# A change to a kernel

A Trainium2 kernel in Tile for eight cores. Each change is traced through the code before it is run; then its result is given, and at the end why.

## The inputs

From the reference program:

~~~python
kernel_name = 'mk_conv_preact_d2_conv_nchw32_r4_a6f6dc'
_drawn_inputs = setup_float32
def setup_float32(seed: int=0):
    np.random.seed(seed)
    _w = jnp.asarray
    def _rec_inputs():
        import jax
        import jax.numpy as jnp
        _gk = jax.random.key(0)
        x = -0.0003482 + 1 * jax.random.normal(jax.random.fold_in(_gk, 1), (16, 32, 48, 48), jnp.float32)
        return x
    x = _rec_inputs()
    def _L0_conv_setup():
        import jax, jax.numpy as jnp
        import numpy as np
        K = 9
        PAD = 4
        N_OUT, C_IN = (32, 32)
        def _gaussian_kernels(weight, k):
            sx, sy = (weight[..., 0], weight[..., 1])
            rad = weight[..., 2] / 180.0 * jnp.pi
            c, s = (jnp.cos(rad), jnp.sin(rad))
            sx2, sy2 = (sx * sx, sy * sy)
            a = c * c * sx2 + s * s * sy2
            b = c * s * (sx2 - sy2)
            d = s * s * sx2 + c * c * sy2
            det = a * d - b * b
            ia, ib, id_ = (d / det, -b / det, a / det)
            ax = jnp.arange(k, dtype=jnp.float32) - k // 2
            xx = ax[None, :]
            yy = ax[:, None]
            q = ia[..., None, None] * (xx * xx) + 2.0 * ib[..., None, None] * (xx * yy) + id_[..., None, None] * (yy * yy)
            ker = jnp.exp(-0.5 * q)
            return ker / jnp.sum(ker, axis=(-2, -1), keepdims=True)
        key = jax.random.key(0)
        k1, k2, k3, k4, k5 = jax.random.split(key, 5)
        x = jax.random.normal(k1, (16, C_IN, 48, 48), jnp.float32)
        sx = jax.random.uniform(k2, (N_OUT, C_IN), jnp.float32, 0.2, 4.0)
        sy = jax.random.uniform(k3, (N_OUT, C_IN), jnp.float32, 0.2, 4.0)
        th = jax.random.uniform(k4, (N_OUT, C_IN), jnp.float32, 0.0, 2.0 * np.pi)
        weight = jnp.stack([sx, sy, th], axis=-1)
        bias = jax.random.normal(k5, (N_OUT,), jnp.float32) * 0.01
        return {'x': x, 'weight': weight, 'bias': bias}
    _L0_conv_all = _L0_conv_setup()
    _L0_conv_in = {k: v for k, v in _L0_conv_all.items() if k in ('weight', 'bias')}
    del _L0_conv_all
    def _L1_conv_setup():
        import jax, jax.numpy as jnp
        import numpy as np
        key = jax.random.key(0)
        k1, k2 = jax.random.split(key)
        x = jax.random.normal(k1, (8, 32, 63, 63), dtype=jnp.float32)
        weight = jax.random.normal(k2, (32, 32, 5, 5), dtype=jnp.float32)
        return {'x': x, 'weight': weight}
    _L1_conv_all = _L1_conv_setup()
    _L1_conv_in = {k: v for k, v in _L1_conv_all.items() if k in ('weight',)}
    del _L1_conv_all
    return {'x': x, 'L0_conv_weight': _L0_conv_in['weight'], 'L0_conv_bias': _L0_conv_in['bias'], 'L1_conv_weight': _L1_conv_in['weight']}
def setup_float32(seed=0):
    import zlib
    import numpy as np
    out = dict(_drawn_inputs(seed))
    spreads = {}
    factors = {'L0_conv_bias': 8.0}
    for name, (base, spread) in spreads.items():
        noise = np.random.default_rng([zlib.crc32(name.encode()), seed]).standard_normal(out[name].shape)
        drawn = base * np.exp(spread * noise) if base else spread * noise
        out[name] = jnp.asarray(drawn.astype(out[name].dtype))
    for name, factor in factors.items():
        out[name] = (out[name] * factor).astype(out[name].dtype)
    return out
def setup_inputs():
    return {k: jnp.asarray(v).astype(jnp.bfloat16) for k, v in setup_float32(0).items()}
~~~

## The kernel

This version passes the check below.

~~~python
import math
import numpy as np
from concourse import bass, mybir
from concourse.libnrt import PhysicalAddress, get_dma_mask_from_physical, logical_to_physical_core_id
F32 = mybir.dt.float32
F32R = mybir.dt.float32r
BF = mybir.dt.bfloat16
U32 = mybir.dt.uint32
AF = mybir.ActivationFunctionType
ALU = mybir.AluOpType
EPS = 1e-5
MAGIC = 12582912.0
WARM0, WARM1 = 1, 5
PW = 52
C2_SHIFT = [(0, 0), (0, 1), (2, 0), (3, 0)]
C2_BASE = [(0, 3), (1, 2), (1, 0), (0, 1), (1, 4), (0, 0), (2, 3), (2, 1)]
def c2_taps():
    left = {(y, x) for y in range(5) for x in range(5)}
    plan = {}
    for g, (by, bx) in enumerate(C2_BASE):
        for q, (sy, sx) in enumerate(C2_SHIFT):
            t = (by + sy, bx + sx)
            plan[g, q] = t if t in left else None
            left.discard(t)
    assert not left
    return plan
def input_shard_spec():
    return {"x": (("core_a", "core_b", "hbm"), None, None, None)}
def tables():
    p = np.arange(128)
    q, c = p // 32, p % 32
    s = np.zeros((128, 32), np.float32)
    s[:, 0] = (q + 1.0) ** 2
    s[:, 1] = -(q + 1.0)
    for i in range(4):
        y = i + 1.0
        s[:, 4 + i] = y * y
        s[:, 8 + i] = y
        s[:, 12 + i] = -y
    for B in range(3):
        s[:, 16 + B] = (3.0 * B + q - 4) ** 2
    s[:, 19] = EPS
    s[:, 20] = EPS * 4608.0**2
    s[:, 21] = math.log(4608.0)
    same = c[:, None] == c[None, :]
    back = same & (q[:, None] == 3 - q[None, :])
    pair = (c[:, None] // 2) == (c[None, :] // 2)
    h = np.concatenate([same * 1.0, back * 1.0, pair * 1.0], axis=1).astype(np.float32)
    h = (h.view(np.uint32) >> 16).astype(np.uint16)
    g = pair / np.float32(4608.0)
    return np.concatenate([s, np.ascontiguousarray(h).view(np.float32), g.astype(np.float32)], axis=1)
def bc(ap, n, axis):
    ap = ap.unsqueeze(axis)
    shape = list(ap.shape)
    shape[axis] = n
    return ap.broadcast_to(shape)
def kernel(tc, ins, outs):
    nc = tc.nc
    x, w1, bias, w2 = ins["x"], ins["L0_conv_weight"], ins["L0_conv_bias"], ins["L1_conv_weight"]
    out = outs[0]
    v, a, pe, gp = nc.vector, nc.scalar, nc.tensor, nc.gpsimd
    ET = mybir.EngineType
    with tc.sbuf_pool(name="sb", bufs=1) as sp, tc.psum_pool(name="ps", bufs=1) as pp:
        T = sp.tile([128, 352], F32, name="T")
        twos = sp.tile([128, 128], BF, name="twos")
        W0 = sp.tile([128, 96], BF, name="W0")
        w2s = sp.tile([32, 800], BF, name="w2s")
        biasb = sp.tile([128, 1], BF, name="biasb")
        L = [sp.tile([128, 12, 48], BF, name=f"L{b}") for b in range(2)]
        R = [sp.tile([128, 2320], BF, name=f"R{b}") for b in range(2)]
        XH = [sp.tile([128, 57, PW], BF, name=f"XH{b}") for b in range(2)]
        XV = [sp.tile([128, 54, PW], BF, name=f"XV{b}") for b in range(2)]
        D0 = [sp.tile([128, 29, PW], BF, name=f"D0{b}") for b in range(2)]
        D2 = [sp.tile([128, 28, PW], BF, name=f"D2{b}") for b in range(2)]
        x1 = [sp.tile([128, 16, 52], BF, name=f"x1{b}") for b in range(2)]
        Q = [sp.tile([128, 55, 52], BF, name=f"Q{b}") for b in range(2)]
        GT = [sp.tile([128, 8, 6, 48], BF, name=f"GT{i}") for i in range(4)]
        Z = sp.tile([128, 288], BF, name="Z")
        biasf = sp.tile([128, 1], F32, name="biasf")
        junk = sp.tile([128, 576], BF, name="junk")
        junkv = sp.tile([128, 576], BF, name="junkv")
        wT = sp.tile([128, 3, 32], BF, name="wT")
        sq = sp.tile([128, 2, 32], F32, name="sq")
        uv = sp.tile([128, 2, 32], F32, name="uv")
        ang = sp.tile([128, 3, 32], F32, name="ang")
        sn = sp.tile([128, 2, 32], F32, name="sn")
        cf = sp.tile([128, 8, 32], F32, name="cf")
        CY = sp.tile([128, 4, 32], F32, name="CY")
        VV = sp.tile([128, 4, 32], F32, name="VV")
        OO = sp.tile([128, 8, 32], F32, name="OO")
        EH = sp.tile([128, 9, 32], F32, name="EH")
        EV = sp.tile([128, 3, 32], F32, name="EV")
        KH = sp.tile([128, 2, 9, 32], BF, name="KH")
        KB = sp.tile([128, 2, 4, 32], BF, name="KB")
        KV = sp.tile([128, 3, 32], BF, name="KV")
        WH = sp.tile([128, 2, 9, 32], BF, name="WH")
        WB = sp.tile([128, 2, 4, 32], BF, name="WB")
        WV = sp.tile([128, 3, 32], BF, name="WV")
        rk = sp.tile([128, 32], BF, name="rk")
        ident = sp.tile([128, 32], BF, name="ident")
        um = sp.tile([128, 288], F32, name="um")
        W2 = sp.tile([128, 8, 32], BF, name="W2")
        S2 = sp.tile([128, 32], BF, name="S2")
        mh = [sp.tile([128, 1], BF, name=f"mh{b}") for b in range(2)]
        hl = [sp.tile([128, 2, 1 + 3 * i], BF, name=f"hl{i}") for i in range(2)]
        S2t = sp.tile([128, 6, 32], F32, name="S2t")
        W2r = [sp.tile([128, 8, 32], BF, name=f"W2r{b}") for b in range(2)]
        mvA = [sp.tile([128, 12], F32, name=f"mvA{b}") for b in range(2)]
        mvB = [sp.tile([128, 12], F32, name=f"mvB{b}") for b in range(2)]
        uu = [sp.tile([128, 2, 288], F32, name=f"uu{b}") for b in range(2)]
        sumk = pp.tile([128, 96], F32, name="sumk")
        aux = pp.tile([128, 384], F32, name="aux")
        xs = [sumk[:, 32:96], aux[:, 320:384]]
        w2p = aux[:, 64:320].rearrange("p (g o) -> p g o", g=8)
        flat = lambda t: t.rearrange("p a b -> p (a b)")
        as3 = lambda t: t.rearrange("p (r w) -> p r w", w=48)
        S = T[:, 0:32]
        G = T[:, 224:352].bitcast(F32R)
        half = T[:, 32:224].bitcast(BF)
        ones, back, pairs = (half[:, 128 * i : 128 * i + 128] for i in range(3))
        tab = nc.inline_tensor(tables())
        def acc(name):
            return pp.tile([128, 288], F32, name=name, tag="acc", bufs=6)
        pm2 = [acc("m2_0"), None]
        def warm(n, first):
            for i in range(n):
                pe.matmul(pm2[0][:], lhsT=Z[:, 0:128], rhs=Z[:], start=first and i == 0, stop=False)
        def load_l(b):
            nc.sync.dma_start(out=flat(L[b][:]), in_=x[b].rearrange("c (g r) w -> g c (r w)", g=4))
        def load_r(b, q):
            nc.sync.dma_start(
                out=R[b][32 * q : 32 * q + 32, 4 - q : 2308 - q], in_=x[b].rearrange("c h w -> c (h w)")
            )
        def square_sum(mv, b):
            a.activation(junk[:], flat(L[b][:]), AF.Square, accum_out=mv[:, 1:2])
        def plain_mm(b):
            for i in range(9):
                pe.matmul(
                    xs[b],
                    lhsT=pairs,
                    rhs=flat(L[b][:])[:, 64 * i : 64 * i + 64],
                    start=i == 0,
                    stop=i == 8,
                )
        def stats_mm(mv, col, n):
            for i in range(n):
                pe.matmul(aux[:, col : col + 2], lhsT=G, rhs=mv[:, 2 * i : 2 * i + 2].bitcast(F32R), start=i == 0, stop=i == n - 1)
        def square_mm(mv, col):
            pe.matmul(aux[:, col : col + 2], lhsT=G, rhs=mv[:, 0:2].bitcast(F32R), start=True, stop=True)
        def tiny_mm(col, lhsT, rhs, start, stop):
            for g in range(4):
                pe.matmul(
                    aux[32 * g : 32 * g + 32, col : col + rhs.shape[1]], lhsT=lhsT[:, 32 * g : 32 * g + 32], rhs=rhs,
                    start=start, stop=stop, tile_position=(0, 32 * g),
                )
        def split(t, src, eng):
            n = src.shape[1]
            eng.tensor_copy(t[:, 0, 0:n], src)
            eng.tensor_tensor(t[:, 1, 0:n], src, t[:, 0, 0:n], op=ALU.subtract)
        def sums_mm(t, col, n):
            for k in range(2):
                tiny_mm(col, pairs, t[:, k, 0:n], k == 0, k == 1)
        def mean_x(b):
            v.tensor_scalar(
                junkv[:, 0:64], xs[b], 1.0 / 4608.0, 0.0,
                op0=ALU.mult, op1=ALU.add, accum_out=mvA[b][:, 4:5],
            )
        def negsq_x(b):
            mv = mvA[b]
            v.scalar_tensor_tensor(
                mv[:, 6:7], mv[:, 4:5], mv[:, 4:5], S[:, 19:20], op0=ALU.mult, op1=ALU.subtract, reverse1=True
            )
        def stats_dve(mv, col):
            m = aux[:, col : col + 1]
            v.scalar_tensor_tensor(mv[:, 6:7], m, m, S[:, 19:20], op0=ALU.mult, op1=ALU.subtract, reverse1=True)
            v.tensor_copy(mv[:, 4:5], m)
        def sums_dve(mv, col):
            v.tensor_copy(mv[:, 2:4], aux[:, col : col + 2])
            v.tensor_tensor(mv[:, 0:2], mv[:, 2:4], aux[:, col + 2 : col + 4], op=ALU.add)
            m = mv[:, 0:1]
            v.scalar_tensor_tensor(mv[:, 6:7], m, m, S[:, 20:21], op0=ALU.mult, op1=ALU.subtract, reverse1=True)
            v.tensor_scalar(mv[:, 4:5], m, 1.0 / 4608.0, None, op0=ALU.mult)
        def stats_ln(mv, col, scale=1.0):
            e2 = mv[:, 1:2] if col is None else aux[:, col + 1 : col + 2]
            a.activation(mv[:, 7:8], e2, AF.Ln, bias=mv[:, 6:7], scale=scale)
        def stats_exp(mv, over=0.0):
            a.activation(mv[:, 8:9], mv[:, 7:8], AF.Exp, scale=-0.5, bias=over)
        def stats_act(mv, col):
            stats_ln(mv, col)
            stats_exp(mv)
        def norm_shift(b):
            mv = mvA[b]
            v.scalar_tensor_tensor(mv[:, 9:10], mv[:, 4:5], -1.0, mv[:, 8:9], op0=ALU.mult, op1=ALU.mult)
        def norm_x(b, lo, hi, eng):
            mv = mvA[b]
            win = R[b][:]
            win = bass.AP(win.tensor, win.offset + 48 * lo, [list(win.ap[0]), [48, hi - lo], [1, 52]])
            dst = XH[b][:, 4 + lo : 4 + hi, 0:52]
            if eng is a:
                a.activation(dst, win, AF.Identity, scale=mv[:, 8:9], bias=mv[:, 9:10])
            elif eng is gp:
                eng.tensor_scalar(dst, win, mv[:, 8:9], mv[:, 9:10], op0=ALU.mult, op1=ALU.add)
            else:
                eng.tensor_scalar(dst, win, mv[:, 4:5], mv[:, 8:9], op0=ALU.subtract, op1=ALU.mult)
        def pad_cols(b, q, eng):
            f = flat(XH[b][32 * q : 32 * q + 32])
            s = 3 * PW + 52 - q
            d = f[:, s : s + 49 * PW].rearrange("p (i j) -> p i j", j=PW)[:, :, 0 : PW - 48]
            if eng is a:
                a.activation(d, Z[32 * q : 32 * q + 32, 0:196].rearrange("p (i j) -> p i j", j=4), AF.Copy)
            else:
                eng.memset(d, 0.0)
        def load_v(b, q):
            src = flat(XH[b][0:32])
            nc.sync.dma_start(
                out=flat(XV[b][32 * q : 32 * q + 32]), in_=src[:, PW * q + 4 : PW * q + 4 + 54 * PW]
            )
        def diff0(b, lo, hi, eng):
            eng.tensor_tensor(
                D0[b][:, lo:hi], XH[b][:, 2 * lo : 2 * hi : 2, :], XH[b][:, 2 * lo + 1 : 2 * hi + 1 : 2, :], op=ALU.subtract
            )
        def diff2(b):
            v.tensor_tensor(D2[b][:, 0:27], XH[b][:, 2:56:2, :], XH[b][:, 1:55:2, :], op=ALU.subtract)
        pos1 = {dy: (0 if dy == 4 else (dy - 4 if dy > 4 else 8 - dy)) for dy in range(9)}
        tap = lambda bb, dy: WH[:, bb, pos1[dy] if bb else pos1[8 - dy]]
        pair = [{1: 0, 0: 1, 2: 2, 3: 3}, {2: 0, 3: 1, 1: 2, 0: 3}]
        wb = lambda bb, k: WB[:, bb, pair[bb][k]] if k < 4 else tap(bb, 8)
        COL = (0, 5)
        def mm(ps, lhsT, src, row, step, per_g, col, first, last, kk=128):
            base = src[0:kk]
            for g in range(4):
                r0 = row + per_g * g
                pe.matmul(
                    ps[32 * g : 32 * g + 32, :],
                    lhsT=lhsT[0:kk],
                    rhs=bass.AP(base.tensor, base.offset + 52 * r0 + col, [list(base.ap[0]), [52 * step, 6], [1, 48]]),
                    start=first,
                    stop=last,
                    tile_position=(0, 32 * g),
                )
        def conv_m2(b, bb, lo=0, hi=5):
            if b and bb:
                pm2[b] = acc(f"m2_{b}")
            for k in range(lo, hi):
                n = k + 5 * (1 - bb)
                mm(pm2[b], wb(bb, k), XH[b], 2 * k + 1, 2, 12, COL[bb], b == 1 and n == 0, n == 9)
        def conv_h(b, p, ps, lo=0, hi=10):
            D = D2[b] if p else D0[b]
            for n, (bb, k) in enumerate([(bb, k) for bb in (0, 1) for k in range(5 - p)]):
                if lo <= n < hi:
                    mm(ps, tap(bb, 2 * k + p), D, k, 1, 6, COL[bb], n == 0, False)
        def conv_v(b, p, ps):
            for B in range(3):
                mm(ps, WV[:, B], XV[b], p + 3 * B, 2, 12, 0, False, B == 2, kk=96)
        def pre_evac(b):
            a.activation(um[:], pm2[b][:], AF.Identity, bias=mvA[b][:, 10:11])
        def pre_add(b, h):
            gp.tensor_tensor(as3(uu[b][:, h]), as3(um[:]), L[b][:, h:12:2, :], op=ALU.add)
        def evac1(b, h, ps):
            v.scalar_tensor_tensor(
                x1[b][:, 1 + h : 13 : 2, 1:49],
                as3(ps[:]), 0.0, as3(uu[b][:, h]), op0=ALU.add, op1=ALU.add,
                accum_out=mvB[b][:, 2 * h : 2 * h + 1],
            )
        def pads1(b, h, v):
            pads_cols(b, h, v)
            pads_rows(b, h, v)
        def pads_cols(b, h, v):
            t = x1[b][:, 1 + h : 13 : 2, :]
            v.tensor_copy(t[:, :, 0:52:51], t[:, :, 2:4])
            v.tensor_copy(t[:, :, 49:51], t[:, :, 47:45:-1])
        def pads_rows(b, h, v):
            if h == 0:
                v.tensor_copy(x1[b][96:128, 13, :], x1[b][96:128, 11, :])
                v.tensor_copy(x1[b][96:128, 15, :], x1[b][0:32, 3, :])
            else:
                v.tensor_copy(x1[b][0:32, 0, :], x1[b][0:32, 2, :])
                v.tensor_copy(x1[b][96:128, 14, :], x1[b][96:128, 10, :])
        def square1(b, h):
            a.activation(
                as3(junk[:, 0:288]), x1[b][:, 1 + h : 13 : 2, 1:49], AF.Square, accum_out=mvB[b][:, 2 * h + 1 : 2 * h + 2]
            )
        def spread(b, h, q, g, eng, cut=None):
            sy, sx = C2_SHIFT[q]
            lo, hi = (0 if g == 0 else 1), (16 if g == 3 else 13)
            step = 1
            if h is not None:
                lo, step = (1, 2) if h == 0 else ((0 if g == 0 else 2), 2)
            if cut is not None:
                lo, hi = (lo + 4, hi) if cut else (lo, lo + 3)
            r0 = 12 * g + 3 - sy
            d = Q[b][32 * q : 32 * q + 32, r0 + lo : r0 + hi : step, 0 : 52 - sx]
            s = x1[b][32 * g : 32 * g + 32, lo:hi:step, sx:52]
            if eng is a:
                a.activation(d, s, AF.Copy)
            elif eng is nc.sync:
                eng.dma_start(out=d, in_=s)
            else:
                eng.tensor_copy(d, s)
        def shift_copy(b, q, eng, rows=55):
            sy, sx = C2_SHIFT[q]
            o = sy * 52 + sx
            src, dst = flat(Q[b][0:32]), flat(Q[b][32 * q : 32 * q + 32])
            eng.dma_start(out=dst[:, 156 : rows * 52 - o], in_=src[:, 156 + o : rows * 52])
        def scale2(b):
            mv = mvB[b]
            v.tensor_scalar(W2r[b][:], W2[:], mv[:, 8:9], None, op0=ALU.mult)
        def shift2(b):
            mv = mvB[b]
            v.tensor_tensor(mh[b][:], mv[:, 4:5], mv[:, 8:9], op=ALU.mult)
        def const_mm(b):
            for g in range(4):
                pe.matmul(
                    aux[32 * g : 32 * g + 32, 20 + b : 21 + b], lhsT=S2[:], rhs=mh[b][:], start=True, stop=True, tile_position=(0, 32 * g)
                )
        def const_dve(b):
            v.scalar_tensor_tensor(
                mvB[b][:, 10:11], aux[:, 20 + b : 21 + b], -1.0, mvA[b][:, 4:5], op0=ALU.mult, op1=ALU.add
            )
        def conv2(b, h, mid=None, at=4, add=False):
            ps = acc(f"c2_{b}_{h}")
            if add:
                mm(ps, ident[:], Q[b], 6 * h + 4, 1, 12, 1, True, False)
            for g, (by, bx) in enumerate(C2_BASE):
                if mid and g == at:
                    mid()
                mm(ps, W2r[b][:, g], Q[b], by + 6 * h + 3, 1, 12, bx, g == 0 and not add, g == 7)
            return ps
        def conv2_tall(b, h, mid=None):
            ps = acc(f"c2_{b}_{h}")
            mm(ps, ident[:], Q[b], 24 * h + 4, 1, 6, 1, True, False)
            for g, (by, bx) in enumerate(C2_BASE):
                if mid and g == 3:
                    mid()
                mm(ps, W2r[b][:, g], Q[b], by + 24 * h + 3, 1, 6, bx, False, g == 7)
            return ps
        def evac2_tall(b, h, ps):
            v.tensor_scalar(GT[2 * b + h][:, 0], as3(ps[:]), mvB[b][:, 10:11], None, op0=ALU.add)
        def evac2(b, h, ps):
            v.scalar_tensor_tensor(
                GT[2 * b + h][:, 0], as3(ps[:]), mvB[b][:, 10:11], x1[b][:, 1 + 6 * h : 7 + 6 * h, 1:49],
                op0=ALU.add, op1=ALU.add,
            )
        group = [list(range(8))]
        with tc.collective(replica_groups=group, shared_outs=[t[:, 1:8] for t in GT], sems=6) as cc:
            with tc.manual_schedule(engines={ET.PE, ET.DVE, ET.Activation, ET.SP, ET.Pool}):
                a.preload_act_table(AF.Sin)
                v.memset(Z[:].bitcast(U32), 0)
                for b in range(2):
                    v.memset(R[b][:, 0:4].bitcast(U32), 0)
                    v.memset(R[b][:, 2304:2320].bitcast(U32), 0)
                nc.sync.dma_start(out=W0[:], in_=bass.AP(w1[:, :, :].tensor, 0, [[0, 4], [96, 32], [1, 96]]))
                load_l(0)
                nc.sync.dma_start(out=T[:], in_=tab[:, :])
                for q in range(4):
                    load_r(0, q)
                nc.sync.dma_start(out=w2s[:], in_=w2[:, :, :, :].rearrange("o c ky kx -> o (c ky kx)"))
                load_l(1)
                for q in range(4):
                    load_r(1, q)
                nc.sync.dma_start(out=biasb[:], in_=bass.AP(bias[:].tensor, 0, [[0, 4], [1, 32], [1, 1]]))
                def zero_rows(b):
                    f = flat(XH[b][:])
                    gp.memset(f[:, 0 : 4 * PW].bitcast(U32), 0)
                    gp.memset(f[:, 52 * PW : 57 * PW].bitcast(U32), 0)
                for b in range(2):
                    gp.memset(mvA[b][:, 0:1], 0.0)
                    zero_rows(b)
                    gp.memset(D0[b][:, 28, 0:2], 0.0)
                    gp.memset(D2[b][:, 27, 0:2], 0.0)
                    gp.memset(Q[b][96:128, 52, :], 0.0)
                    gp.memset(Q[b][32:64, :, 51:52], 0.0)
                gp.memset(ident[:], 0.0)
                gp.tensor_copy(ident[0:32, :], ones[0:32, 0:32])
                warm(WARM0, True)
                v.transpose(wT[:], W0[:].rearrange("p (c t) -> p t c", t=3))
                v.tensor_scalar(ang[:, 1], wT[:, 2], 1.0 / 180.0, MAGIC, op0=ALU.mult, op1=ALU.add)
                v.tensor_scalar(ang[:, 0], wT[:, 2], 1.0 / 180.0, None, op0=ALU.mult)
                v.scalar_tensor_tensor(sq[:], wT[:, 0:2], -2.0, wT[:, 0:2], op0=ALU.mult, op1=ALU.mult)
                v.scalar_tensor_tensor(ang[:, 2], ang[:, 1], MAGIC, ang[:, 0], op0=ALU.subtract, op1=ALU.subtract)
                v.reciprocal(uv[:], sq[:])
                a.activation(sn[:, 1], ang[:, 2], AF.Sin, scale=2 * math.pi * 0.9999999)
                a.activation(sn[:, 0], ang[:, 2], AF.Sin, scale=math.pi * 0.9999999)
                square_sum(mvA[0], 0)
                a.preload_act_table_set("natural_log_exp_and_others")
                d, w, A0, C0, dx = (cf[:, i] for i in range(5))
                v.tensor_tensor(cf[:, 5], sn[:, 0], sn[:, 0], op=ALU.mult)
                v.tensor_tensor(d, uv[:, 0], uv[:, 1], op=ALU.subtract)
                v.tensor_scalar(twos[:], ones, 2.0, None, op0=ALU.mult)
                v.tensor_tensor(w, cf[:, 5], d, op=ALU.mult)
                v.scalar_tensor_tensor(dx, d, S[:, 1:2], sn[:, 1], op0=ALU.mult, op1=ALU.mult)
                gp.tensor_tensor(OO[:], bc(dx, 8, 1), bc(S[:, 8:16], 32, 2), op=ALU.mult)
                plain_mm(0)
                square_mm(mvA[0], 0)
                v.tensor_tensor(C0, uv[:, 1], w, op=ALU.add)
                v.tensor_tensor(A0, uv[:, 0], w, op=ALU.subtract)
                mean_x(0)
                gp.tensor_scalar(EH[:, 0], A0, S[:, 0:1], None, op0=ALU.mult)
                gp.tensor_tensor(EV[:], bc(C0, 3, 1), bc(S[:, 16:19], 32, 2), op=ALU.mult)
                v.tensor_tensor(CY[:], bc(C0, 4, 1), bc(S[:, 4:8], 32, 2), op=ALU.mult)
                negsq_x(0)
                v.scalar_tensor_tensor(VV[:], bc(A0, 4, 1), S[:, 0:1], CY[:], op0=ALU.mult, op1=ALU.add)
                v.tensor_copy(junkv[:, 0:1], OO[:, 7, 31:32])
                v.tensor_tensor(
                    EH[:, 1:9].rearrange("p (s y) o -> p s y o", s=2), bc(VV[:], 2, 1),
                    OO[:].rearrange("p (s y) o -> p s y o", s=2), op=ALU.add,
                )
                stats_ln(mvA[0], 0)
                a.activation(junk[:, 0:1], EH[:, 0, 0:1], AF.Copy)
                stats_exp(mvA[0])
                a.activation(KH[:, 1], EH[:], AF.Exp)
                a.activation(KV[:], EV[:], AF.Exp)
                norm_shift(0)
                norm_x(0, 0, 34, v)
                norm_x(0, 34, 44, gp)
                norm_x(0, 44, 48, a)
                warm(WARM1, False)
                plan = c2_taps()
                w2v = w2s[:].rearrange("o (c t) -> o t c", t=25)
                def conv2_weights(lo, hi):
                    for g in range(lo, hi):
                        for q in range(4):
                            t = plan[g, q]
                            ky, kx = (4 - t[0], 4 - t[1]) if t else (0, 0)
                            pe.matmul(
                                w2p[32 * q : 32 * q + 32, g],
                                lhsT=w2v[:, ky * 5 + kx],
                                rhs=ones[0:32, 0:32] if t else Z[0:32, 0:32],
                                start=True,
                                stop=True,
                                tile_position=(0, 32 * q),
                            )
                conv2_weights(0, 5)
                warm(1, False)
                for y in range(9):
                    pe.matmul(sumk[:, 0:32], lhsT=twos[:], rhs=KH[:, 1, y], start=y == 0, stop=False)
                for B in range(3):
                    pe.matmul(sumk[:, 0:32], lhsT=ones[0:96], rhs=KV[0:96, B], start=False, stop=B == 2)
                mirror = acc("mirror")
                pe.matmul(mirror[:], lhsT=back, rhs=KH[:, 1].rearrange("p y o -> p (y o)"), start=True, stop=True)
                plain_mm(1)
                conv2_weights(5, 8)
                v.tensor_tensor(KB[:, 1, 0:2], KH[:, 1, 0:4:2], KH[:, 1, 1:4:2], op=ALU.add)
                v.tensor_tensor(KB[:, 1, 2:4], KH[:, 1, 5:9:2], KH[:, 1, 6:9:2], op=ALU.add)
                with nc.allow_low_precision(reason="the weights it scales are bf16"):
                    v.reciprocal(rk[:], sumk[:, 0:32])
                pad_cols(0, 0, v)
                v.tensor_tensor(WB[:, 1], KB[:, 1], bc(rk[:], 4, 1), op=ALU.mult)
                pad_cols(0, 2, v)
                v.tensor_tensor(WH[:, 1, 4], KH[:, 1, 4], rk[:], op=ALU.mult)
                pad_cols(0, 1, gp)
                pad_cols(0, 3, gp)
                for q in range(3):
                    load_v(0, q)
                a.activation(KH[:, 0], mirror[:].rearrange("p (y o) -> p y o", o=32), AF.Copy)
                square_sum(mvA[1], 1)
                v.tensor_tensor(KB[:, 0, 0:2], KH[:, 0, 1:5:2], KH[:, 0, 2:5:2], op=ALU.add)
                v.tensor_tensor(KB[:, 0, 2:4], KH[:, 0, 0:7:6], KH[:, 0, 5:8:2], op=ALU.add)
                v.tensor_tensor(WB[:, 0], KB[:, 0], bc(rk[:], 4, 1), op=ALU.mult)
                v.tensor_tensor(WH[:, 0, 8], KH[:, 0, 8], rk[:], op=ALU.mult)
                mean_x(1)
                gp.tensor_tensor(WH[:, 0, 0:8], KH[:, 0, 0:8], bc(rk[:], 8, 1), op=ALU.mult)
                conv_m2(0, 1)
                split(hl[0], mvA[1][:, 1:2], gp)
                gp.tensor_tensor(WH[:, 1, 0:4], KH[:, 1, 0:4], bc(rk[:], 4, 1), op=ALU.mult)
                gp.tensor_tensor(WH[:, 1, 5:9], KH[:, 1, 5:9], bc(rk[:], 4, 1), op=ALU.mult)
                gp.tensor_tensor(WV[:], KV[:], bc(rk[:], 3, 1), op=ALU.mult)
                conv_m2(0, 0, 0, 3)
                sums_mm(hl[0], 3, 1)
                conv_m2(0, 0, 3)
                a.activation(biasf[:], biasb[:], AF.Copy)
                a.activation(mvA[0][:, 10:11], mvA[0][:, 4:5], AF.Identity, scale=-1.0, bias=biasf[:])
                diff0(0, 0, 28, v)
                negsq_x(1)
                stats_ln(mvA[1], 2, 1.0 / 4608.0)
                stats_exp(mvA[1])
                p1 = [acc("m1_0"), None]
                p3 = [acc("m3_0"), None]
                conv_h(0, 0, p1[0])
                pre_evac(0)
                pre_add(0, 0)
                diff2(0)
                norm_shift(1)
                conv_h(0, 1, p3[0], 0, 4)
                norm_x(1, 0, 8, a)
                a.activation(W2[:], w2p, AF.Copy)
                norm_x(1, 8, 48, v)
                for q in range(4):
                    pad_cols(1, q, a if q % 2 else v)
                a.activation(mvA[1][:, 10:11], mvA[1][:, 4:5], AF.Identity, scale=-1.0, bias=biasf[:])
                pre_add(0, 1)
                gp.tensor_tensor(S2t[:, 0:4], W2[:, 0:4], W2[:, 4:8], op=ALU.add)
                for q in range(3):
                    load_v(1, q)
                conv_v(0, 0, p1[0])
                conv_h(0, 1, p3[0], 4)
                conv_v(0, 1, p3[0])
                evac1(0, 0, p1[0])
                diff0(1, 0, 18, v)
                square1(0, 0)
                pads1(0, 0, gp)
                for g in range(2, 4):
                    spread(0, 0, 0, g, gp)
                for g in range(2):
                    spread(0, 0, 0, g, a)
                evac1(0, 1, p3[0])
                square1(0, 1)
                diff0(1, 18, 28, v)
                pads_cols(0, 1, v)
                v.tensor_copy(hl[1][:, 0, 0:2], mvB[0][:, 0:2])
                spread(0, 1, 0, 2, a)
                spread(0, 1, 0, 1, v)
                pads_rows(0, 1, v)
                v.tensor_copy(hl[1][:, 0, 2:4], mvB[0][:, 2:4])
                spread(0, 1, 0, 0, v)
                spread(0, 1, 0, 3, v)
                v.tensor_tensor(hl[1][:, 1], mvB[0][:, 0:4], hl[1][:, 0], op=ALU.subtract)
                gp.tensor_tensor(S2t[:, 4:6], S2t[:, 0:2], S2t[:, 2:4], op=ALU.add)
                gp.tensor_tensor(S2[:], S2t[:, 4], S2t[:, 5], op=ALU.add)
                shift_copy(0, 2, nc.sync)
                conv_m2(1, 1)
                conv_m2(1, 0)
                pre_evac(1)
                pre_add(1, 0)
                shift_copy(0, 1, gp, 40)
                p1[1], p3[1] = acc("m1_1"), acc("m3_1")
                conv_h(1, 0, p1[1], 0, 7)
                sums_mm(hl[1], 8, 4)
                diff2(1)
                sums_dve(mvB[0], 8)
                conv_h(1, 0, p1[1], 7)
                conv_v(1, 0, p1[1])
                pre_add(1, 1)
                spread(0, None, 3, 3, v)
                spread(0, None, 1, 3, v)
                for g in range(2):
                    spread(0, None, 3, g, a)
                spread(0, None, 3, 2, a)
                stats_ln(mvB[0], None, 4608.0)
                stats_exp(mvB[0], S[:, 21:22])
                evac1(1, 0, p1[1])
                square1(1, 0)
                pads_cols(1, 0, v)
                shift2(0)
                scale2(0)
                pads_rows(1, 0, v)
                conv_h(1, 1, p3[1])
                conv_v(1, 1, p3[1])
                c00 = conv2(0, 0, mid=lambda: const_mm(0), at=2)
                blocks = [(q, g) for g in range(4) for q in range(4)]
                def copies(h, lo, hi, eng, cut=None):
                    for q, g in blocks[lo:hi]:
                        spread(1, h, q, g, eng, cut)
                copies(0, 4, 6, nc.sync)
                copies(0, 8, 9, nc.sync)
                copies(0, 12, 14, nc.sync)
                copies(0, 1, 3, a)
                copies(0, 6, 8, gp)
                copies(0, 11, 12, gp)
                copies(0, 0, 1, v)
                evac1(1, 1, p3[1])
                copies(0, 9, 10, v)
                square1(1, 1)
                copies(0, 3, 4, a)
                pads_cols(1, 1, v)
                const_dve(0)
                pads_rows(1, 1, v)
                copies(0, 10, 11, v)
                c01 = conv2(0, 1, mid=lambda: stats_mm(mvB[1], 6, 2), at=1, add=True)
                copies(1, 4, 8, gp)
                copies(1, 1, 2, a)
                evac2(0, 0, c00)
                stats_dve(mvB[1], 6)
                stats_act(mvB[1], 6)
                copies(1, 0, 1, v)
                copies(1, 2, 4, v)
                copies(1, 10, 12, v, 0)
                scale2(1)
                shift2(1)
                a.activation(GT[1][:, 0], as3(c01[:]), AF.Identity, bias=mvB[0][:, 10:11])
                copies(0, 14, 15, a)
                copies(1, 12, 13, gp)
                copies(1, 14, 15, gp)
                copies(1, 8, 10, v)
                copies(1, 10, 12, v, 1)
                copies(1, 13, 14, v)
                copies(1, 15, 16, v)
                copies(0, 15, 16, v)
                c10 = conv2_tall(1, 0, mid=lambda: const_mm(1))
                const_dve(1)
                c11 = conv2_tall(1, 1)
                evac2_tall(1, 0, c10)
                evac2_tall(1, 1, c11)
            for arm in tc.SwitchCoreId([ET.Pool, ET.SP, ET.Activation], n=128):
                rank = arm.logical % 8
                base = arm.logical - rank
                def phys(r):
                    return logical_to_physical_core_id(base + r, arm.node_id_4, trn_type="TRN2")
                if rank == 0:
                    cc.wait_entry_barrier(synchronizes=[t[:, 1:8] for t in GT])
                    first = get_dma_mask_from_physical(phys(1), phys(0)).bit_count()
                    total = sum(get_dma_mask_from_physical(phys(r), phys(0)).bit_count() for r in range(1, 8))
                    tall = ("(g h y)", "(h g y)")
                    def store_rank(i, r, eng):
                        b, h = i // 2, i % 2
                        eng.dma_start(
                            out=out[2 * r + b].rearrange(f"c {tall[b]} w -> h g c (y w)", g=4, h=2)[h],
                            in_=GT[i][:, r].rearrange("p y w -> p (y w)"),
                        )
                    def store(i):
                        b, h = i // 2, i % 2
                        lo = 1
                        if i < 2:
                            cc.wait_inc(cc.sems[4 + i], first, acquire=[GT[i][:, 1:2]])
                            store_rank(i, 1, gp)
                            lo = 2
                        cc.wait_inc(cc.sems[i], total - (first if i < 2 else 0), acquire=[GT[i][:, lo:8]])
                        rows = out[:, :, :, :].rearrange(f"(r b) c {tall[b]} w -> b h g c r (y w)", b=2, g=4, h=2)
                        for g in range(4):
                            (nc.sync, a, nc.sync, gp)[g].dma_start(
                                out=rows[b, h, g][:, lo:8],
                                in_=GT[i][32 * g : 32 * g + 32, lo:8].rearrange("p r y w -> p r (y w)"),
                            )
                    with tc.manual_schedule(engines={ET.Pool, ET.SP, ET.Activation}):
                        store_rank(0, 0, nc.sync)
                        store_rank(1, 0, a)
                        for i in range(4):
                            store(i)
                            if i < 2:
                                store_rank(i + 2, 0, (nc.sync, gp)[i])
                else:
                    pa = PhysicalAddress.from_phys(phys(0), node_id=arm.node_id_4)
                    for i in range(4):
                        cc.remote_dma(
                            GT[i][:, rank].rearrange("p y w -> p (y w)"),
                            GT[i][:, 0].rearrange("p y w -> p (y w)"),
                            remote_sem=cc.sems[4 + i if rank == 1 and i < 2 else i],
                            pid=pa.pnc,
                            routing_id=pa.rid,
                            dma_engine_mask=get_dma_mask_from_physical(phys(rank), phys(0)),
                        )
~~~

## The check

Each version is built for the chip and then run in the instruction-level simulator with its race detector on. The run must end, and the outputs must be finite and agree with the reference within bounds. A version can fail by a data race, a semaphore race, a deadlock, NaN or inf, wrong values, a read of memory that it has not written, or a refusal by the build. The simulator fills memory that was never written with NaN and refuses most reads of bytes that still belong to an earlier tile. Tile gives a tile its slot at its first write; tiles of one tag take their slots in the order in which the code first writes them, while other ready work may be reordered; a deadlock over slots is found when the kernel is built.

## Change 1, to the kernel above

~~~diff
--- before.py
+++ after.py
@@ -358,7 +358,6 @@
                 load_l(1)
                 for q in range(4):
                     load_r(1, q)
-                nc.sync.dma_start(out=biasb[:], in_=bass.AP(bias[:].tensor, 0, [[0, 4], [1, 32], [1, 1]]))
                 def zero_rows(b):
                     f = flat(XH[b][:])
                     gp.memset(f[:, 0 : 4 * PW].bitcast(U32), 0)
@@ -465,11 +464,10 @@
                 gp.tensor_tensor(WH[:, 1, 0:4], KH[:, 1, 0:4], bc(rk[:], 4, 1), op=ALU.mult)
                 gp.tensor_tensor(WH[:, 1, 5:9], KH[:, 1, 5:9], bc(rk[:], 4, 1), op=ALU.mult)
                 gp.tensor_tensor(WV[:], KV[:], bc(rk[:], 3, 1), op=ALU.mult)
+                gp.dma_start(out=biasb[:], in_=bass.AP(bias[:].tensor, 0, [[0, 4], [1, 32], [1, 1]]))
                 conv_m2(0, 0, 0, 3)
                 sums_mm(hl[0], 3, 1)
                 conv_m2(0, 0, 3)
-                a.activation(biasf[:], biasb[:], AF.Copy)
-                a.activation(mvA[0][:, 10:11], mvA[0][:, 4:5], AF.Identity, scale=-1.0, bias=biasf[:])
                 diff0(0, 0, 28, v)
                 negsq_x(1)
                 stats_ln(mvA[1], 2, 1.0 / 4608.0)
@@ -487,6 +485,8 @@
                 norm_x(1, 8, 48, v)
                 for q in range(4):
                     pad_cols(1, q, a if q % 2 else v)
+                a.activation(biasf[:], biasb[:], AF.Copy)
+                a.activation(mvA[0][:, 10:11], mvA[0][:, 4:5], AF.Identity, scale=-1.0, bias=biasf[:])
                 a.activation(mvA[1][:, 10:11], mvA[1][:, 4:5], AF.Identity, scale=-1.0, bias=biasf[:])
                 pre_add(0, 1)
                 gp.tensor_tensor(S2t[:, 0:4], W2[:, 0:4], W2[:, 4:8], op=ALU.add)
~~~

### Trace

1. The diff, in its order.
 - Hunk 1 removes the SP load of `biasb` ([128, 1] BF) that followed `load_r(1, q)`.
 - Hunk 2 adds the same load as `gp.dma_start`, after the Pool multiply into `WV`. It also removes two ACT instructions that stood before `diff0(0, 0, 28, v)`: the copy `biasb`→`biasf`, and the write of `mvA[0][:, 10:11]`.
 - Hunk 3 adds those two ACT instructions again after the `pad_cols(1, q, ...)` loop, just before the write of `mvA[1][:, 10:11]`.
 - No shape, pool tag, PSUM bank or collective semaphore changes.

2. Hunk 1: does a reader of `biasb` lose its writer? The only reader is `a.activation(biasf[:], biasb[:], AF.Copy)`, now in hunk 3. The only writer is the `gp.dma_start` of hunk 2, which stands earlier in program text. Tile therefore sees a read after a write and makes the wait. The other SP loads keep their order, and none touches `biasb`. This closes on the new DMA line.

3. Hunk 2, the new DMA: is it legal from Pool? Source `bias` is bf16 (`setup_inputs` casts everything) and the destination is BF, so there is no cast. The pattern `[[0, 4], [1, 32], [1, 1]]` covers 4·32·1 = 128 elements, and the destination has 128 partitions of one element. The source's zero step only repeats reads; each destination element is named once. The destination is SBUF, and the Trainium skill's DMA page allows plain transfers from the GpSimd queue. Its descriptors may be delayed by VectorE's use of the shared ports, which costs time only. Pool is in the engine set of the manual schedule. Neighbours on Pool are the `WV` multiply before and `pre_add(0, 0)` after; neither uses `biasb`. It closes as legal.

4. Hunk 2, the removed ACT pair: who reads what it wrote? `biasf` is read by the writes of `mvA[0][:, 10:11]` and `mvA[1][:, 10:11]`. In the new text the `biasf` copy stands immediately before both, so `biasf` itself is in order.
 Column 10 of `mvA[b]` is read by `pre_evac(b)`: `a.activation(um[:], pm2[b][:], AF.Identity, bias=mvA[b][:, 10:11])`. The question is whether both calls come after their writes.

5. The order of ACT work around the move, as printed:
 - `stats_ln(mvA[1], 2, 1.0 / 4608.0)`, `stats_exp(mvA[1])`;
 - `pre_evac(0)`, after `conv_h(0, 0, p1[0])`;
 - `norm_x(1, 0, 8, a)` and the copy of `w2p` into `W2`;
 - `pad_cols(1, 1, a)` and `pad_cols(1, 3, a)`;
 - the copy into `biasf`, then `mvA[0][:, 10:11]`, then `mvA[1][:, 10:11]`.
 So for b = 0 the read precedes the write. For b = 1, `pre_evac(1)` stands much later, after `conv_m2(1, 0)`, and is served.

6. Does another line write `mvA[0]` column 10 earlier?
 - `gp.memset(mvA[b][:, 0:1], 0.0)` covers column 0.
 - `square_sum` writes column 1, `mean_x` 4, `negsq_x` 6.
 - `stats_ln` writes 7, `stats_exp` 8, `norm_shift` 9.
 - `const_dve` writes column 10, but of `mvB[b]`.
 - `sums_dve` and `stats_dve` are called with `mvB` only.
 Columns 2, 3, 5, 10 and 11 of `mvA[0]` are thus unwritten when `pre_evac(0)` is reached. The tile has its slot already, from the column 0 memset, so the allocation does not object by itself.

7. Can the schedule put the later write first? Dependencies follow traced order: the read by `pre_evac(0)` comes first, so the later write to the same bytes is a write after read and must follow it. Both are on ACT in a manual schedule; the Trainium skill states that ScalarE's queue is strict FIFO. No reordering rescues the read. The same dependence makes this no data race.

8. What the read gives: the bias operand is 128 never-written fp32 values, filled with NaN by the simulator. If execution went on, `um` becomes NaN in all 288 columns. `pre_add(0, 0)` carries it to `uu[0][:, 0]`, `evac1(0, 0, ...)` to `x1[0]`, and then to `GT[0]` and `GT[1]`.

9. Remaining: hunk 3's operands are the same tiles and engine as before. `mvA[0][:, 4:5]` is written by `mean_x(0)` much earlier, and the late rewrite of column 10 has no further reader, because `const_dve(0)` reads column 4. No wait cycle arises, since the Pool DMA depends on no ACT result of hunk 3.

10. Weighing: one fault, certain on every schedule. `pre_evac(0)` uses `mvA[0][:, 10:11]` before its only writer. The first event is a read of never-written memory; NaN in `um` and the outputs is its consequence, so E is the nearest alternative. The forecast is failure by the unwritten read.

Verdict before the run: it reads memory that it has not written, or goes out of bounds (chance of passing: 2 in 100).

### Result

The version read memory that it had not written, or went out of bounds.

~~~text
concourse.bass_interp.WorkerFailure: Worker process crashed during simulation: 1 (exit code 1), 2 (exit code 1), 3 (exit code 1), 4 (exit code 1), 5 (exit code 1), 6 (exit code 1), 7 (exit code 1), 8 (exit code 1)
Worker 1 raised RuntimeError: Attempt to read data for sbuf tensor mvA0_158 (id: 64) accessed memory that's uninitialized
(The other workers' errors are in this exception's `raised`, and on stderr.)
~~~

## Trying a fix

Steps 5 and 6 found it: the message's `mvA0_158` is `mvA[0]`, whose column 10 `pre_evac(0)` reads before hunk 3 writes it. The repair must put the two ACT writes ahead of that read, while `biasb` stays loaded from Pool.

~~~diff
--- before.py
+++ after.py
@@ -476,4 +476,6 @@
                 p3 = [acc("m3_0"), None]
                 conv_h(0, 0, p1[0])
+                a.activation(biasf[:], biasb[:], AF.Copy)
+                a.activation(mvA[0][:, 10:11], mvA[0][:, 4:5], AF.Identity, scale=-1.0, bias=biasf[:])
                 pre_evac(0)
                 pre_add(0, 0)
@@ -486,6 +488,4 @@
                 for q in range(4):
                     pad_cols(1, q, a if q % 2 else v)
-                a.activation(biasf[:], biasb[:], AF.Copy)
-                a.activation(mvA[0][:, 10:11], mvA[0][:, 4:5], AF.Identity, scale=-1.0, bias=biasf[:])
                 a.activation(mvA[1][:, 10:11], mvA[1][:, 4:5], AF.Identity, scale=-1.0, bias=biasf[:])
                 pre_add(0, 1)
~~~

The Pool DMA fills `biasb`, then ACT writes `biasf` and column 10 of `mvA[0]`, then `pre_evac(0)` reads it. `mvA[1]` column 10 still follows `biasf` and precedes `pre_evac(1)`. ACT now waits for the DMA earlier, but that DMA depends on no ACT work placed after the pair, so no cycle arises. No tile or bank is added. The remaining risk is a second fault that the first one hid, which looks small. Chance of passing: 95 in 100.

The patched version was refused by the build.

~~~text
[INTERNAL_ERROR] [NCC_INLA001] Unhandled exception with message: === BIR verification failed ===
Reason: Instruction output is consumed by FP32r matmult I-234 but is not rounded to FP32r
Instruction: I-217
Opcode: Activation
Instruction Source: (Activation: I-217)Source Kernel "test_kernel:timed_kernel"File "kernel.py",line 135
~~~

### A second try, on top of the first

The first fault no longer shows; the build now refuses another point. Counting back from FP32r matmul I-234 in traced order: nine matmuls of `plain_mm(0)`, one Pool and five VectorE instructions and a table preload lie between it and Activation I-217. So I-234 is likely `square_mm(mvA[0], 0)`, and I-217 `square_sum(mvA[0], 0)`, whose `accum_out` leaves plain F32 in column 1. The matmul reads it through `bitcast(F32R)`, which rounds nothing. The change edits neither line, and what made the build object only now is not shown. A repair must end the unrounded FP32r reading: reading both operands as F32 does so without touching the `biasb` move. `stats_mm` reads the accumulators of `evac1` and `square1` the same way and is mended too.

~~~diff
--- before.py
+++ after.py
@@ -116,5 +116,5 @@
         as3 = lambda t: t.rearrange("p (r w) -> p r w", w=48)
         S = T[:, 0:32]
-        G = T[:, 224:352].bitcast(F32R)
+        G = T[:, 224:352]
         half = T[:, 32:224].bitcast(BF)
         ones, back, pairs = (half[:, 128 * i : 128 * i + 128] for i in range(3))
@@ -145,7 +145,7 @@
         def stats_mm(mv, col, n):
             for i in range(n):
-                pe.matmul(aux[:, col : col + 2], lhsT=G, rhs=mv[:, 2 * i : 2 * i + 2].bitcast(F32R), start=i == 0, stop=i == n - 1)
+                pe.matmul(aux[:, col : col + 2], lhsT=G, rhs=mv[:, 2 * i : 2 * i + 2], start=i == 0, stop=i == n - 1)
         def square_mm(mv, col):
-            pe.matmul(aux[:, col : col + 2], lhsT=G, rhs=mv[:, 0:2].bitcast(F32R), start=True, stop=True)
+            pe.matmul(aux[:, col : col + 2], lhsT=G, rhs=mv[:, 0:2], start=True, stop=True)
         def tiny_mm(col, lhsT, rhs, start, stop):
             for g in range(4):
~~~

Both statistics matmuls now take F32 operands, so no instruction is left whose input must be rounded to FP32r. Shapes, PSUM columns, start flags and waits stay as they were, and the sums lose no precision. The risk is that the refusal has a second cause which the message does not name, since the starting version passed with the same FP32r lines, or that the build treats a full F32 matmul differently. That keeps the chance moderate to good. Chance of passing: 77 in 100.

The patched version passed the check.

The run confirms that the build accepts the patched version and that its check passes; it was not run on a chip. Moving the pair ahead of `pre_evac(0)` cures the unwritten read and keeps the Pool load. The F32 edits give up FP32r in both statistics matmuls. The message's line 135 is the activation in `square_sum`, by the line numbers of the diff's hunks. Of its two calls only `square_sum(mvA[0], 0)` feeds an FP32r matmul, so I-217 is that call and I-234 is `square_mm(mvA[0], 0)`, as the count of instructions also gives. The starting version passed with those lines, so why the refusal arose stays open, and the `stats_mm` hunk is not proven alone.

## Why change 1 failed

The deciding fact is the order of the code: dependencies follow program order, so a later write cannot serve an earlier read. Both instructions are on ScalarE, whose queue the Trainium skill calls strict FIFO. Before the change the pair stood ahead of `diff0(0, 0, 28, v)`, and so ahead of `pre_evac(0)`.

The second message gives its own rule: the build can refuse an FP32r matmul whose producer has not rounded its output to FP32r. With F32 operands in `square_mm` and `stats_mm` the rule has nothing to refuse there.

A chip would be harmed by change 1 (not run): ScalarE would add leftover SBUF bytes as the bias, which enter `um`, `uu[0]` and `x1[0]` with no error.

The trace in hindsight. Steps 4 to 6 decided it: `pre_evac(0)` is the reader, the ACT order places it before the moved write, and the list of columns shows no other writer. Step 9 calls the late write of column 10 a rewrite, but it is the first write, as step 6 shows. The result settles that the checker stops at the read itself, so the NaN chain in step 8 was never reached. Step 3's legality of the Pool load of `biasb` is supported by the patched version, which keeps that load where the change put it. The trace did not foresee the FP32r refusal that met the first try.

To carry over. When a change delays a small producer so that its input can load later, list every reader of each byte it writes, per image index, and confirm that the first reader still stands after it; here the `b = 1` reader did and the `b = 0` reader did not.
